# A change to a kernel

A Trainium2 kernel in Tile for eight cores. Each change is traced through the code before it is run; then its result is given, and at the end why.

## The inputs

From the reference program:

~~~python
kernel_name = 'mk_flamingo_gated_d1_seqx_r4_ed6da2'
~~~

The reference program's inputs, by name, type and shape, before any split over the cores:

~~~text
x: bfloat16 [8, 512, 512]
ctx_2048: bfloat16 [8, 1601, 512]
g_xattn: bfloat16 [1]
g_ffn: bfloat16 [1]
L0_xattn_wq: bfloat16 [512, 512]
L0_xattn_bq: bfloat16 [512]
L0_xattn_wkv: bfloat16 [1024, 512]
L0_xattn_bkv: bfloat16 [1024]
L0_xattn_wp: bfloat16 [512, 512]
L0_xattn_bp: bfloat16 [512]
L0_ffn_gate_w: bfloat16 [32, 512]
L0_ffn_gate_bias: bfloat16 [32]
L0_ffn_w1: bfloat16 [32, 512, 256]
L0_ffn_w2: bfloat16 [32, 256, 512]
L0_ffn_w3: bfloat16 [32, 512, 256]
L0_ffn_shared_gate: bfloat16 [512, 512]
L0_ffn_shared_up: bfloat16 [512, 512]
L0_ffn_shared_down: bfloat16 [512, 512]
~~~

## The kernel

This version passes the check below. Parts that the changes do not touch are left out, as marked.

~~~python
import numpy as np
import concourse.bass as bass
import concourse.tile as tile
from concourse import mybir
BF = mybir.dt.bfloat16
F16 = mybir.dt.float16
F32 = mybir.dt.float32
I32 = mybir.dt.int32
U32 = mybir.dt.uint32
ALU = mybir.AluOpType
ACTF = mybir.ActivationFunctionType
AX = mybir.AxisListType
PSUM = bass.MemoryType.PSUM
GROUPS = [list(range(8))]
MAGIC = 12582912.0
M = 1601
MT = 13
LAST = M - 12 * 128
# ... lines 19 to 24 stand in the diff
    return {
        "x": (ALLAX, None, None),
        "ctx_2048": (ALLAX, None, None),
        "L0_ffn_w1": (ALLAX, None, None),
        "L0_ffn_w2": (ALLAX, None, None),
        "L0_ffn_w3": (ALLAX, None, None),
    }
def mrows(i):
    return 128 if i < 12 else LAST
def kernel(tc, ins, outs):
# ... lines 35 to 41 stand in the diff
    wk_cm = tc.tile_pool(name="wk", bufs=2)
    wk = wk_cm.__enter__()
    sm_cm = tc.tile_pool(name="sm", bufs=4)
    sm = sm_cm.__enter__()
    att_cm = tc.tile_pool(name="att", bufs=1)
    att = att_cm.__enter__()
    ap_cm = tc.tile_pool(name="ap", bufs=2, reuse_waits="tile")
    ap = ap_cm.__enter__()
    hd_cm = tc.tile_pool(name="hd", bufs=1)
    hd = hd_cm.__enter__()
# ... lines 52 to 65 left out
    A.dma_start(out=wq[:, 0, :], in_=wqin[:, 0, :])
# ... lines 67 to 76 left out
    with nc.allow_non_contiguous_dma(reason="bias columns"):
        A.dma_start(out=bqc[:], in_=ins["L0_xattn_bq"][:].rearrange("(t p) -> p t", p=128))
    with nc.allow_non_contiguous_dma(reason="last row"):
        SY.dma_start(out=ctxT[:, :, 1600:1601], in_=cin[1600:1601, :].rearrange("o (k p) -> p k o", p=128))
    bvb = cst.tile([128, 512], BF, name="bvb")
    SY.dma_start(out=bvb[:], in_=ins["L0_xattn_bkv"][512:1024].unsqueeze(0).to_broadcast([128, 512]))
    SY.dma_start(out=gg[:, 0:1], in_=ins["g_xattn"][:].unsqueeze(0).to_broadcast([128, 1]))
    SY.dma_start(out=gg[:, 1:2], in_=ins["g_ffn"][:].unsqueeze(0).to_broadcast([128, 1]))
    bpb = cst.tile([128, 512], BF, name="bpb")
    SY.dma_start(out=bpb[:], in_=ins["L0_xattn_bp"][:].unsqueeze(0).to_broadcast([128, 512]))
    gbb = cst.tile([128, 32], BF, name="gbb")
    SY.dma_start(out=gbb[:], in_=ins["L0_ffn_gate_bias"][:].unsqueeze(0).to_broadcast([128, 32]))
# ... lines 89 to 95 left out
    A.activation(warm[:], nshift[:], ACTF.Exp)
    magic = cst.tile([128, 1], F32, name="magic")
    V.memset(magic[:], MAGIC)
    Di = cst.tile([128, 128], I32, name="Di")
    G.iota(Di[:], pattern=[[1, 128]], base=0, channel_multiplier=-1)
    mhalf = cst.tile([128, 1], F32, name="mhalf")
    G.memset(mhalf[:], -0.5)
# ... lines 103 to 105 left out
    V.tensor_single_scalar(ident[:], D[:], 0.0, op=ALU.is_equal)
    ident32 = cst.tile([128, 128], F32, name="ident32")
    V.tensor_copy(ident32[:], ident[:])
    ones32 = cst.tile([128, 128], F32, name="ones32")
    G.memset(ones32[:], 1.0)
    tri = cst.tile([128, 128], BF, name="tri")
    ones = cst.tile([128, 128], BF, name="ones")
    it32i = cst.tile([128, 32], I32, name="it32i")
    G.iota(it32i[:], pattern=[[1, 32]], base=0, channel_multiplier=0)
    it32 = cst.tile([128, 32], F32, name="it32")
    rowi = cst.tile([128, 1], I32, name="rowi")
    G.iota(rowi[:], pattern=[[0, 1]], base=0, channel_multiplier=1)
    rowf = cst.tile([128, 1], F32, name="rowf")
    zt = cst.tile([128, RW], BF, name="zt")
    dup = cst.tile([128, 2, 2, 2, 32], F32, name="dup")
    for pp_ in range(2):
        V.tensor_copy(dup[:, pp_], ident32[:, 64 * pp_:64 * pp_ + 64].rearrange("x (a d) -> x a d", d=32).unsqueeze(2).to_broadcast([128, 2, 2, 32]))
    lowi = cst.tile([128, 1], I32, name="lowi")
# ... lines 124 to 129 left out
    tg = cst.tile([128, 2], F32, name="tg")
    tgfh = cst.tile([128, 1], F32, name="tgfh")
    dloc = nc.dram_tensor("dloc", [32 * 128, RW], BF)
# ... lines 133 to 148 left out
    def run(*gens):
        gens = list(gens)
        while gens:
            for gn in list(gens):
                try:
                    next(gn)
                except StopIteration:
                    gens.remove(gn)
    def g_stats(src, tagp, res):
        st = sm.tile([128, 6], F32, name="st", tag="st" + tagp)
        V.bn_stats(st[:], src)
        yield
        mv = sm.tile([128, 2], F32, name="mv", tag="mv" + tagp)
        V.bn_aggr(mv[:], st[:])
        yield
        ve = sm.tile([128, 1], F32, name="ve", tag="ve" + tagp)
        V.tensor_single_scalar(ve[:], mv[:, 1:2], 1e-5, op=ALU.add)
        rstd = sm.tile([128, 1], F32, name="rstd", tag="rs" + tagp)
        G.tensor_tensor(out=rstd[:], in0=ve[:], in1=mhalf[:], op=ALU.pow)
        yield
        res["ln"] = (mv, rstd)
    def layer_stats(src, tagp):
        r = {}
        run(g_stats(src, tagp, r))
        return r["ln"]
    def round_clamp(src, inv, dst, eng):
        r1 = wk.tile([128, 512], F32, name="r1", tag="r1")
        if eng is A:
            A.activation(r1[:], src, ACTF.Identity, scale=inv, bias=magic[:])
        else:
            eng.tensor_scalar(out=r1[:], in0=src, scalar1=inv, scalar2=MAGIC, op0=ALU.mult, op1=ALU.add)
        V.tensor_scalar(out=dst, in0=r1[:], scalar1=-MAGIC, scalar2=127.0, op0=ALU.add, op1=ALU.min)
    def g_quant(src, tagp, res):
        am = sm.tile([128, 1], F32, name="am", tag="am" + tagp)
        V.tensor_reduce(out=am[:], in_=src, axis=AX.X, op=ALU.max, apply_absolute_value=True)
        yield
        V.tensor_single_scalar(am[:], am[:], 127.0 * 1e-8, op=ALU.max)
        yield
        inv = sm.tile([128, 1], F32, name="inv", tag="inv" + tagp)
        V.reciprocal(inv[:], am[:])
        yield
        V.tensor_single_scalar(inv[:], inv[:], 127.0, op=ALU.mult)
        s = sm.tile([128, 1], F32, name="s", tag="s" + tagp)
        V.tensor_single_scalar(s[:], am[:], 1.0 / 127.0, op=ALU.mult)
        yield
        res["q"] = (s, inv)
    def quant_scale(src, tagp):
        r = {}
        run(g_quant(src, tagp, r))
        return r["q"]
    def weight_scale(wt, o0, o1, s, inv, tagp):
        n = o1 - o0
        am = sm.tile([128, n], F32, name="am", tag="wam" + tagp, bufs=1)
        for o in range(o0, o1):
            V.tensor_reduce(out=am[:, o - o0:o - o0 + 1], in_=wt[:, o, :], axis=AX.X, op=ALU.max, apply_absolute_value=True)
            yield
        sh = sm.tile([128, n], BF, name="wsh", tag="wsh" + tagp, bufs=1)
        lo = sm.tile([128, n], F32, name="wlo", tag="wlo" + tagp, bufs=1)
        r = sm.tile([128, n], F32, name="wr", tag="wr" + tagp, bufs=1)
        V.tensor_single_scalar(s, am[:], 1.0 / 127.0, op=ALU.mult)
        yield
        for it in range(2):
            V.tensor_copy(sh[:], s)
            yield
            V.tensor_tensor(out=lo[:], in0=s, in1=sh[:], op=ALU.subtract)
            yield
            V.scalar_tensor_tensor(out=r[:], in0=sh[:], scalar=-127.0, in1=am[:], op0=ALU.mult, op1=ALU.add)
            yield
            V.scalar_tensor_tensor(out=r[:], in0=lo[:], scalar=-127.0, in1=r[:], op0=ALU.mult, op1=ALU.add)
            yield
            if it == 0:
                V.scalar_tensor_tensor(out=s, in0=r[:], scalar=1.0 / 127.0, in1=s, op0=ALU.mult, op1=ALU.add)
                yield
        V.tensor_single_scalar(am[:], am[:], 127.0 * 1e-8, op=ALU.max)
        yield
        V.tensor_single_scalar(s, s, 1e-8, op=ALU.max)
        yield
        f = sm.tile([128, n], F32, name="wf", tag="wf" + tagp, bufs=1)
        V.scalar_tensor_tensor(out=f[:], in0=am[:], scalar=-(2.0 ** -25), in1=r[:], op0=ALU.mult, op1=ALU.is_gt)
        yield
        V.tensor_single_scalar(r[:], r[:], 0.0, op=ALU.not_equal)
        yield
        V.scalar_tensor_tensor(out=f[:], in0=f[:], scalar=-2.0, in1=r[:], op0=ALU.mult, op1=ALU.add)
        yield
        V.tensor_scalar(out=f[:], in0=f[:], scalar1=2.0 ** -21, scalar2=1.0, op0=ALU.mult, op1=ALU.add)
        yield
        V.reciprocal(inv, am[:])
        yield
        V.scalar_tensor_tensor(out=inv, in0=inv, scalar=127.0, in1=f[:], op0=ALU.mult, op1=ALU.mult)
        yield
    q2 = att.tile([128, 8, 512], F16, name="q2")
    KT2 = att.tile([128, 8, MT * 128], F16, name="KT2", tag="KT2")
    Va = att.tile([128, MT, 16, 33], F16, name="Va", tag="Va")
    xqT = att.tile([128, 4, 512], BF, name="xqT", tag="xqT")
    sxb = att.tile([128, 512], F32, name="sxb")
    wpT = cst.tile([128, 4, 512], BF, name="wpT")
    swp = cst.tile([128, 512], F32, name="swp")
    gwT = cst.tile([128, 4, 32], F32, name="gwT")
# ... lines 247 to 251 left out
    osb = [None] * 4
    base = cst.tile([128, 4, 512], F32, name="base")
    selb = cst.tile([128, 4, 32], BF, name="selb")
    ps_cm = tc.tile_pool(name="ps", bufs=2, space=PSUM)
    ps = ps_cm.__enter__()
    pS_cm = tc.tile_pool(name="pS", bufs=2, space=PSUM)
    pS = pS_cm.__enter__()
    pA_cm = tc.tile_pool(name="pA", bufs=2, space=PSUM)
    pA = pA_cm.__enter__()
    def transpose4(src_fn, dst, rows=128, eng=None, clamp=False):
        pt = ps.tile([128, 4, 128], src_fn(0).dtype, name="pt", tag="m")
        for k in range(4):
            T.transpose(pt[:, k, :rows], src_fn(k), ident[:rows, :rows])
        if clamp:
            V.tensor_single_scalar(dst, pt[:, :, :rows], -127.0, op=ALU.max)
        elif eng is A:
            A.copy(dst, pt[:, :, :rows])
        else:
            V.tensor_copy(dst, pt[:, :, :rows])
    def bcast_row(s, dst, scalar=None):
        sdg = sm.tile([128, 128], F32, name="sdiag", tag="sdiag", bufs=2)
        V.tensor_single_scalar(sdg[:], ident32[:], s, op=ALU.mult)
        psx = ps.tile([128, 128], F32, name="psx", tag="m")
        T.matmul(psx[:], ones32[:], sdg[:], start=True, stop=True)
        if scalar is None:
            V.tensor_copy(dst, psx[:])
        else:
            V.tensor_single_scalar(dst, psx[:], scalar, op=ALU.mult)
    pre = {}
    def wq_pre(o0, o1, eng):
        yield from weight_scale(wq, o0, o1, swq[:, o0:o1, 0], invq[:, o0:o1], "q%d" % o0)
        for o in range(o0, o1):
            wqd = wk.tile([128, 512], BF, name="wqd", tag="wqd%d" % o, bufs=1)
            round_clamp(wq[:, o, :], invq[:, o:o + 1], wqd[:], eng)
# ... lines 286 to 291 stand in the diff
            T.transpose(pt[:, k, :], wqd[:, k * 128:(k + 1) * 128], ident[:])
        V.tensor_single_scalar(wqT[:, :, o * 128:(o + 1) * 128], pt[:], -127.0, op=ALU.max)
        if o:
            return
        dup_cols(wq0[:], wqT[:, :, 0:128])
        pd = ps.tile([128, 2, 2], F32, name="pd", tag="m")
        for pr in range(2):
            T.matmul(pd[:, pr, :], dup[:, pr].rearrange("x a r d -> x (a r d)"), swq[:, o, :], start=True, stop=True)
        V.tensor_copy(sb2[:, 2 * o:2 * o + 2, :], pd[:])
    def wp_pre():
        yield from weight_scale(wp, 0, 4, swpc[:], invp[:], "p")
        for o in range(4):
            wpd = wk.tile([128, 512], BF, name="wpd", tag="wqd%d" % o, bufs=1)
            round_clamp(wp[:, o, :], invp[:, o:o + 1], wpd[:], G)
# ... lines 306 to 311 stand in the diff
    def x_pre(t, eng):
        r = {}
        yield from g_stats(xs[:, t, :], "x", r)
        mv, rstd = r["ln"]
        xn = wk.tile([128, 512], F32, name="xn", tag="xn")
        V.tensor_scalar(out=xn[:], in0=xs[:, t, :], scalar1=mv[:, 0:1], scalar2=rstd[:], op0=ALU.subtract, op1=ALU.mult)
        yield
        yield from g_quant(xn[:], "x", r)
        s, inv = r["q"]
        xq = wk.tile([128, 512], BF, name="xq", tag="xq", bufs=3)
# ... lines 322 to 327 stand in the diff
    def dup_cols(dst, src):
        dv = dst.rearrange("p k (h r d) -> p k h r d", r=2, d=32)
        for r in range(2):
            V.tensor_copy(dv[:, :, :, r, :], src.rearrange("p k (h d) -> p k h d", d=32))
    def q_dup(pr, t0, t1):
        n = (t1 - t0) * 128
# ... lines 334 to 340 stand in the diff
        V.scalar_tensor_tensor(out=qf[:, :n], in0=qh[:, :n], scalar=nlow[:], in1=qf[:, :n], op0=ALU.mult, op1=ALU.add)
        V.tensor_single_scalar(q2[:, pr, t0 * 128:t1 * 128], qf[:, :n], sb2[:, pr, 1:2], op=ALU.add)
    def q_proj(g, t0, t1):
        n = (t1 - t0) * 128
# ... lines 345 to 351 stand in the diff
        V.scalar_tensor_tensor(out=qh[:, 1, :n], in0=qf[:, :n], scalar=swq[:, g, 1:2], in1=qh[:, 0, :n], op0=ALU.add, op1=ALU.subtract)
        for h in range(4):
            for r in range(2):
                p0 = 64 * (h % 2) + 32 * r
                SY.dma_start(out=q2[p0:p0 + 32, 2 * g + h // 2, t0 * 128:t1 * 128], in_=qh[32 * h:32 * h + 32, r, :n])
    def k_dup(pr, c):
        n = 512 if c < 3 else LAST
        pk = ps.tile([128, 512], F32, name="pk", tag="m")
        for k in range(4):
            T.matmul(pk[:, :n], wk0[:, k, pr * 128:(pr + 1) * 128], ctxT[:, k, c * 512:c * 512 + n], start=(k == 0), stop=(k == 3))
        V.tensor_copy(KT2[:, pr, c * 512:c * 512 + n], pk[:, :n])
    ktg = {}
    def k_proj(g, c):
        n = 512 if c < 3 else LAST
        if c == 0:
            ktg[g] = att.tile([128, MT * 128], F16, name="KTg", tag="KTg", bufs=1)
        pk = ps.tile([128, 512], F32, name="pk", tag="m")
        for k in range(4):
            T.matmul(pk[:, :n], wkvT[:, k, g * 128:(g + 1) * 128], ctxT[:, k, c * 512:c * 512 + n], start=(k == 0), stop=(k == 3))
        V.tensor_copy(ktg[g][:, c * 512:c * 512 + n], pk[:, :n])
# ... lines 372 to 376 left out
    def v_proj(g, c):
        mts = list(range(c * 4, min(c * 4 + 4, MT)))
        r = 128 if c < 3 else LAST
        pv = ps.tile([128, 4, 128], F32, name="pv", tag="m")
        for j, i in enumerate(mts):
            for k in range(4):
                T.matmul(pv[:r, j, :], ctxT[:, k, i * 128:i * 128 + r], wkvT[:, k, 512 + g * 128:512 + (g + 1) * 128], start=(k == 0), stop=(k == 3))
        n = len(mts)
        (A.copy if g == 0 else V.tensor_copy)(Va[:r, c * 4:c * 4 + n, g * 4:g * 4 + 4, 0:32], pv[:r, 0:n, :].rearrange("p j (h d) -> p j h d", d=32))
    SCALE = 1.0 / float(np.sqrt(32.0))
    side = []
    done = set()
    def add(tag, fn, *args):
        side.append((tag, fn, args))
    def pop():
        if side:
            tag, fn, args = side.pop(0)
            fn(*args)
            done.add(tag)
    def need(*tags):
        for tag in tags:
            while tag not in done:
                assert side, tag
                pop()
    def base_prep():
        tbp = wk.tile([128, 512], F32, name="tbp", tag="xn")
        V.tensor_single_scalar(tbp[:], bpb[:], tg[:, 0:1], op=ALU.mult)
        for t in range(4):
            V.tensor_tensor(out=base[:, t, :], in0=xs[:, t, :], in1=tbp[:], op=ALU.add)
    mw = {}
    def gw_prep():
        transpose4(lambda k: gw[:, k * 128:(k + 1) * 128], gwT[:], rows=32)
    def expert_weights():
        hd_cm.__exit__(None, None, None)
        mw["cm"] = tc.tile_pool(name="mw", bufs=1)
        pool = mw["cm"].__enter__()
# ... lines 413 to 420 left out
    def ffn_weights():
        sh["sg"] = att.tile([128, 4, 512], BF, name="sg", tag="xqT")
        sh["su"] = att.tile([128, 4, 512], BF, name="su", tag="wqT")
        sh["sd"] = cst.tile([128, 4, 512], BF, name="sd")
        for n in ("sg", "su", "sd"):
            SY.dma_start(out=sh[n][:], in_=ins["L0_ffn_shared_" + {"sg": "gate", "su": "up", "sd": "down"}[n]].rearrange("(t p) c -> p t c", p=128))
    sh = {}
    def run_(fn, *a):
        run(fn(*a))
    pt = ps.tile([128, 4, 128], BF, name="pt", tag="m")
    for k in range(4):
        T.transpose(pt[:, k, :], wkv[:, k * 128:(k + 1) * 128], ident[:])
    wd = wk0[:].rearrange("p k (h r d) -> p k h r d", r=2, d=32)
    for r in range(2):
        A.copy(wd[:, :, :, r, :], pt[:].rearrange("p k (h d) -> p k h d", d=32))
    for i in range(4):
        transpose4(lambda k: ctx[:, i, k * 128:(k + 1) * 128], ctxT[:, :, i * 128:(i + 1) * 128], eng=A)
    run(x_pre(0, A), wq_pre(0, 1, A))
    G.memset(Va[:, :, :, 32:33], 1.0)
    x_prep(0)
    wq_prep(0)
    k_dup(0, 0)
# ... lines 443 to 462 stand in the diff
        add("", k_proj, g, 0)
        add("", k_proj, g, 1)
        add("", wq_prep, g)
        add("", k_proj, g, 2)
        add("kd%d" % g, k_proj, g, 3)
        add("q%d0" % g, q_proj, g, 0, 4)
        for c in range(4):
# ... lines 470 to 478 stand in the diff
    add("mw", expert_weights)
    add("late", late_consts)
    def qtag(g, qt):
        if g == 0:
            return "q01" if qt else None
        return "q%d0" % g
    units = []
    for g, qt in ((0, 0), (0, 1), (0, 2), (0, 3), (1, 0), (1, 1), (2, 0), (2, 1), (3, 0), (3, 1), (1, 2), (2, 2), (3, 2), (1, 3), (2, 3), (3, 3)):
        for c in range(4):
            for pair in range(2):
                units.append((g, qt, c, pair))
    avs = {}
    avn = {}
    live = {}
    def unit_S(u):
        g, qt, c, pair = u
        if c == 0 and pair == 0 and qtag(g, qt):
            need(qtag(g, qt))
        if g or c:
            need("kd%d" % g if g else "k0%d" % c)
        mts = list(range(c * 4, min(c * 4 + 4, MT)))
        r = 128 if c < 3 else LAST
        S = pS.tile([128, 2, 512], F32, name="S", tag="S")
        for j, mi in enumerate(mts):
            for a in range(2):
                T.matmul(S[:r, a, j * 128:(j + 1) * 128], KT2[64 * a:64 * a + 64, 2 * g + pair, mi * 128:mi * 128 + r],
                         q2[64 * a:64 * a + 64, 2 * g + pair, qt * 128:(qt + 1) * 128], start=True, stop=True, skip_group_check=True)
        live[u] = S
    def unit_exp(u):
        g, qt, c, pair = u
# ... lines 509 to 511 left out
        P = ap.tile([128, 2, 512], F16, name="P", tag="P", bufs=NP)
        A.activation(P[:r, :, :n], S[:r, :, :n], ACTF.Exp, scale=SCALE, bias=nshift[:r, :])
        live[u] = P
    def unit_AV(u):
        g, qt, c, pair = u
        need("v%d%d" % (g, c))
        mts = list(range(c * 4, min(c * 4 + 4, MT)))
        r = 128 if c < 3 else LAST
        if c == 0 and pair == 0:
            avs[(g, qt)] = pA.tile([128, 4, 33], F32, name="av", tag="av")
        av = avs[(g, qt)]
        P = live.pop(u)
        for a in range(2):
            h = pair * 2 + a
            for j, mi in enumerate(mts):
                T.matmul(av[:, h, :], P[:r, a, j * 128:(j + 1) * 128], Va[:r, mi, g * 4 + h, :], start=(c == 0 and pair == 0 and a == 0 and j == 0),
                         stop=(mi == MT - 1), skip_group_check=True)
        if c == 3 and pair == 1:
            if osb[qt] is None:
                osb[qt] = ap.tile([128, 512], F32, name="osb", tag="osb%d" % qt, bufs=1)
            rz = sm.tile([128, 4], F32, name="rz", tag="rz")
            V.reciprocal(rz[:], av[:, :, 32])
            V.tensor_tensor(out=osb[qt][:, g * 128:(g + 1) * 128].rearrange("p (h d) -> p h d", d=32), in0=av[:, :, 0:32],
# ... lines 535 to 694 stand in the diff
        unit_exp(units[n])
        unit_exp(units[n + 1])
        if n + 2 < NU:
            unit_S(units[n + 2])
            unit_S(units[n + 3])
# ... lines 700 to 715 stand in the diff
    moe = ap
    w1, w2, w3 = mw["w"]
    big = att.tile([128, 3, 8, RW], BF, name="big", tag="KT2")
    big2 = att.tile([128, 8, RW], BF, name="big2", tag="Va")
    recv = [big[:, 0], big[:, 1], big[:, 2], big2[:]]
    pM_cm = tc.tile_pool(name="pM", bufs=1, space=PSUM)
    pM = pM_cm.__enter__()
    pc = pM.tile([128, 32], F32, name="pc", tag="c")
    for u in range(4):
        T.matmul(pc[:], ones[:], selb[:, u, :], start=(u == 0), stop=(u == 3))
# ... lines 726 to 728 left out
    with tc.collective(replica_groups=GROUPS, shared_outs=[call[:]] + recv, sems=5) as cc:
        cc.remote_dma_broadcast_einops(call[:], cnt[:], remote_sem=cc.sems[0], rearrange="R p S f -> S p R f")
        dv = dloc[:, :].rearrange("(s i j) h -> i s j h", s=8, i=4)
# ... lines 732 to 739 left out
        V.tensor_tensor(out=bs[:, b, :], in0=bs[:, b - 1, :], in1=call[:, b - 1, :], op=ALU.add)
    bt8 = cst.tile([128, 8], F32, name="bt8")
    V.tensor_single_scalar(bt8[:], it32[:, 0:8], 8.0, op=ALU.mult)
    dump = cst.tile([128, 1], F32, name="dump")
    V.tensor_single_scalar(dump[:], rowf[:], 4096.0, op=ALU.add)
    for i in range(4):
        S8 = moe.tile([128, 8, 128], BF, name="S8", tag="row", bufs=1)
        for b in range(8):
            V.tensor_single_scalar(S8[:, b, :], D[:], bs[:, b, i:i + 1], op=ALU.is_equal)
        px = pM.tile([128, 4, 128], F32, name="px", tag="px")
        for ht in range(4):
            for b in range(8):
                T.matmul(px[:, ht, :], recv[i][:, b, ht * 128:(ht + 1) * 128], S8[:, b, :], start=(b == 0), stop=(b == 7))
        bo = sm.tile([128, 8], F32, name="bo", tag="bo")
        V.tensor_tensor(out=bo[:], in0=recv[i][:, :, 516], in1=bt8[:], op=ALU.mult)
        V.tensor_tensor(out=recv[i][:, :, 514], in0=recv[i][:, :, 514], in1=bo[:], op=ALU.add)
        pm = pM.tile([128, 8], F32, name="pm", tag="pm")
        for b in range(8):
            T.matmul(pm[:], S8[:, b, :], recv[i][:, b, 512:520], start=(b == 0), stop=(b == 7))
        xe = moe.tile([128, 4, 128], BF, name="xe", tag="hT0", bufs=1)
        V.tensor_copy(xe[:], px[:])
# ... lines 761 to 763 left out
        V.tensor_tensor(out=wgt[:], in0=meta[:, 0:1], in1=meta[:, 1:2], op=ALU.add)
        tk = sm.tile([128, 1], F32, name="tk", tag="tk")
        V.scalar_tensor_tensor(out=tk[:], in0=meta[:, 2:3], scalar=64.0, in1=meta[:, 3:4], op0=ALU.mult, op1=ALU.add)
        V.tensor_tensor(out=tk[:], in0=tk[:], in1=dump[:], op=ALU.subtract)
        V.scalar_tensor_tensor(out=tk[:], in0=tk[:], scalar=meta[:, 4:5], in1=dump[:], op0=ALU.mult, op1=ALU.add)
        tki = sm.tile([128, 1], I32, name="tki", tag="tki")
        V.tensor_copy(tki[:], tk[:])
        ph = pM.tile([128, 4, 128], F32, name="ph", tag="ph")
        for f in range(2):
            for k in range(4):
                T.matmul(ph[:, f, :], w1[:, i, k, f * 128:(f + 1) * 128], xe[:, k, :], start=(k == 0), stop=(k == 3))
        for f in range(2):
            for k in range(4):
                T.matmul(ph[:, 2 + f, :], w3[:, i, k, f * 128:(f + 1) * 128], xe[:, k, :], start=(k == 0), stop=(k == 3))
        eth = moe.tile([128, 2, 128], F32, name="eth", tag="th", bufs=1)
        A.activation(eth[:], ph[:, 0:2, :], ACTF.Tanh, scale=0.5)
        esl = moe.tile([128, 2, 128], F32, name="esl", tag="g1", bufs=1)
        V.scalar_tensor_tensor(out=esl[:], in0=eth[:], scalar=1.0, in1=ph[:, 0:2, :], op0=ALU.add, op1=ALU.mult)
        eg = moe.tile([128, 2, 128], BF, name="eg", tag="gt")
        V.tensor_tensor(out=eg[:], in0=ph[:, 2:4, :], in1=esl[:], op=ALU.mult)
        pob = pM.tile([128, 512], F32, name="pob", tag="pob")
        for f in range(2):
            T.matmul(pob[:], eg[:, f, :], w2[:, i, f, :], start=(f == 0), stop=(f == 1))
        ob = moe.tile([128, 512], BF, name="ob", tag="P", bufs=NP)
        V.tensor_single_scalar(ob[:], pob[:], wgt[:], op=ALU.mult)
        G.indirect_dma_start(out=zloc[:, :], out_offset=bass.IndirectOffsetOnAxis(ap=tki[:, 0:1], axis=0), in_=ob[:], in_offset=None,
# ... lines 790 to 793 left out
    fin = [ap.tile([128, 512], BF, name="fin%d" % t, tag="osb%d" % t, bufs=1) for t in range(4)]
# ... lines 795 to 800 left out
    for t in range(4):
        pz = pM.tile([128, 512], F32, name="pz", tag="pob")
        for b in range(8):
            T.matmul(pz[:], ident[:], zr[t][:, b, :], start=(b == 0), stop=(b == 7))
        V.tensor_tensor(out=fin[t][:], in0=pz[:], in1=base[:, t, :], op=ALU.add)
# ... lines 806 to 818 left out
~~~

## The check

Each version is built for the chip and then run in the instruction-level simulator with its race detector on. The run must end, and the outputs must be finite and agree with the reference within bounds. A version can fail by a data race, a semaphore race, a deadlock, NaN or inf, wrong values, a read of memory that it has not written, or a refusal by the build. The simulator fills memory that was never written with NaN and refuses most reads of bytes that still belong to an earlier tile. Tile gives a tile its slot at its first write; tiles of one tag take their slots in the order in which the code first writes them, while other ready work may be reordered; a deadlock over slots is found when the kernel is built.

## Change 1, to the kernel above

~~~diff
--- before.py
+++ after.py
@@ -19,6 +19,8 @@
 RW = 520
 NP = 6
 LAG = 3
+BG = 3
+TW = 4
 SHIFT = 10.0
 ALLAX = ("core_a", "core_b", "hbm")
 def input_shard_spec():
@@ -35,7 +37,7 @@
     nc = tc.nc
     V, A, G, T, SY = nc.vector, nc.scalar, nc.gpsimd, nc.tensor, nc.sync
     out = outs[0]
-    ms_cm = tc.manual_schedule(engines={mybir.EngineType.PE, mybir.EngineType.Activation, mybir.EngineType.SP, mybir.EngineType.DVE, mybir.EngineType.Pool})
+    ms_cm = tc.manual_schedule()
     ms_cm.__enter__()
     cst_cm = tc.tile_pool(name="cst", bufs=1)
     cst = cst_cm.__enter__()
@@ -286,6 +288,8 @@
             pre["wq", o] = wqd
             yield
     def wq_prep(o):
+        if o:
+            bg_done("pwq")
         wqd = pre["wq", o]
         pt = ps.tile([128, 4, 128], BF, name="pt", tag="m")
         for k in range(4):
@@ -306,6 +310,7 @@
             pre["wp", o] = wpd
             yield
     def wp_prep(o):
+        bg_done("pwp")
         wpd = pre["wp", o]
         transpose4(lambda k: wpd[:, k * 128:(k + 1) * 128], wpT[:, :, o * 128:(o + 1) * 128], clamp=True)
         bcast_row(swpc[:, o:o + 1], swp[:, o * 128:(o + 1) * 128], tg[:, 0:1])
@@ -322,6 +327,8 @@
         round_clamp(xn[:], inv[:], xq[:], eng)
         pre["x", t] = (s, xq)
     def x_prep(t):
+        if t:
+            bg_done("px%d" % t)
         s, xq = pre["x", t]
         transpose4(lambda k: xq[:, k * 128:(k + 1) * 128], xqT[:, :, t * 128:(t + 1) * 128], clamp=True)
         bcast_row(s[:], sxb[:, t * 128:(t + 1) * 128])
@@ -334,7 +341,7 @@
         pq = ps.tile([128, 512], F32, name="pq", tag="m")
         for k in range(4):
             T.matmul(pq[:, :n], wq0[:, k, pr * 128:(pr + 1) * 128], xqT[:, k, t0 * 128:t1 * 128], start=(k == 0), stop=(k == 3))
-        qf = wk.tile([128, 512], F32, name="qf", tag="xn")
+        qf = wk.tile([128, 512], F32, name="qf", tag="qf", bufs=1)
         V.scalar_tensor_tensor(out=qf[:, :n], in0=pq[:, :n], scalar=sb2[:, pr, 0:1], in1=sxb[:, t0 * 128:t1 * 128], op0=ALU.mult, op1=ALU.mult)
         qh = wk.tile([128, 512], F16, name="qh", tag="qh")
         V.tensor_single_scalar(qh[:, :n], qf[:, :n], sb2[:, pr, 1:2], op=ALU.add)
@@ -345,7 +352,7 @@
         pq = ps.tile([128, 512], F32, name="pq", tag="m")
         for k in range(4):
             T.matmul(pq[:, :n], wqT[:, k, g * 128:(g + 1) * 128], xqT[:, k, t0 * 128:t1 * 128], start=(k == 0), stop=(k == 3))
-        qf = wk.tile([128, 512], F32, name="qf", tag="xn")
+        qf = wk.tile([128, 512], F32, name="qf", tag="qf", bufs=1)
         V.scalar_tensor_tensor(out=qf[:, :n], in0=pq[:, :n], scalar=swq[:, g, 0:1], in1=sxb[:, t0 * 128:t1 * 128], op0=ALU.mult, op1=ALU.mult)
         qh = wk.tile([128, 2, 512], F16, name="qh", tag="qh2")
         V.tensor_single_scalar(qh[:, 0, :n], qf[:, :n], swq[:, g, 1:2], op=ALU.add)
@@ -443,20 +450,37 @@
     q_dup(0, 0, 1)
     q_dup(1, 0, 1)
     k_dup(1, 0)
-    ms_cm.__exit__(None, None, None)
-    ms_cm = tc.manual_schedule(engines={mybir.EngineType.PE, mybir.EngineType.Activation, mybir.EngineType.SP})
-    ms_cm.__enter__()
-    run(x_pre(1, G), x_pre(2, G))
+    bgs = []
+    def bg(tag, gn):
+        bgs.append([tag, gn])
+    def bg_step(n, only=None):
+        for ent in list(bgs):
+            if only is not None and ent[0] not in only:
+                continue
+            if ent[0].startswith("tail") and any(e[0].startswith("tail") and e is not ent for e in bgs[:bgs.index(ent)]):
+                continue
+            for _ in range(n):
+                try:
+                    next(ent[1])
+                except StopIteration:
+                    bgs.remove(ent)
+                    done.add(ent[0])
+                    break
+    def bg_done(*tags):
+        while any(e[0] in tags for e in bgs):
+            bg_step(1, tags)
+    bg("px1", x_pre(1, G))
+    bg("px2", x_pre(2, G))
     add("v00", v_proj, 0, 0)
     for c in range(1, 4):
         add("kk", k_dup, 0, c)
         add("k0%d" % c, k_dup, 1, c)
         add("v0%d" % c, v_proj, 0, c)
-    add("", run_, x_pre, 3, G)
     add("", x_prep, 1)
     add("", x_prep, 2)
-    add("", run_, wq_pre, 1, 4, G)
+    add("", bg, "px3", x_pre(3, G))
     add("", x_prep, 3)
+    add("", bg, "pwq", wq_pre(1, 4, G))
     add("", q_dup, 0, 1, 4)
     add("q01", q_dup, 1, 1, 4)
     for g in range(1, 4):
@@ -470,9 +494,10 @@
             add("v%d%d" % (g, c), v_proj, g, c)
         if g == 1:
             add("", tg_prep)
-            add("", run_, wp_pre)
             add("base", base_prep)
             add("gw", gw_prep)
+        if g == 3:
+            add("", bg, "pwp", wp_pre())
     for o in range(4):
         add("wp%d" % o, wp_prep, o)
     add("ffnw", ffn_weights)
@@ -535,160 +560,204 @@
                             in1=rz[:].unsqueeze(2).to_broadcast([128, 4, 32]), op=ALU.mult)
             V.tensor_tensor(out=osb[qt][:, g * 128:(g + 1) * 128], in0=osb[qt][:, g * 128:(g + 1) * 128], in1=bvb[:, g * 128:(g + 1) * 128], op=ALU.add)
     pid = G.partition_id()
+    zs = {}
     def tail(t):
-        z = {}
-        def s1():
-            s, inv = quant_scale(osb[t][:], "o")
-            z["s"] = s
-            oq = ap.tile([128, 512], BF, name="oq", tag="oq")
-            round_clamp(osb[t][:], inv[:], oq[:], V)
-            z["oq"] = oq
-        def s2():
-            oq = z["oq"]
-            z["oqT"] = ap.tile([128, 4, 128], BF, name="oqT", tag="oqT")
-            transpose4(lambda k: oq[:, k * 128:(k + 1) * 128], z["oqT"][:], clamp=True)
-        def s3():
-            po = ps.tile([128, 512], F32, name="po", tag="m")
+        z = zs[t] = {}
+        yield from g_quant(osb[t][:], "o", z)
+        s, inv = z["q"]
+        z["s"] = s
+        oq = ap.tile([128, 512], BF, name="oq", tag="oq")
+        round_clamp(osb[t][:], inv[:], oq[:], V)
+        z["oq"] = oq
+        for _ in range(TW):
+            yield
+        oq = z["oq"]
+        z["oqT"] = ap.tile([128, 4, 128], BF, name="oqT", tag="oqT")
+        transpose4(lambda k: oq[:, k * 128:(k + 1) * 128], z["oqT"][:], clamp=True)
+        yield
+        for _ in range(TW):
+            yield
+        po = ps.tile([128, 512], F32, name="po", tag="m")
+        for k in range(4):
+            T.matmul(po[:], z["oqT"][:, k, :], wpT[:, k, :], start=(k == 0), stop=(k == 3))
+        xt = wk.tile([128, 512], F32, name="xt", tag="xn")
+        V.scalar_tensor_tensor(out=xt[:], in0=po[:], scalar=z["s"][:], in1=swp[:], op0=ALU.mult, op1=ALU.mult)
+        yield
+        x1 = base[:, t, :]
+        V.tensor_tensor(out=x1, in0=xt[:], in1=x1, op=ALU.add)
+        yield
+        z["x1"] = x1
+        yield from g_stats(x1, "h", z)
+        mv, rstd = z["ln"]
+        row = ap.tile([128, 4, RW], BF, name="row", tag="row", bufs=1)
+        h32 = ap.tile([128, 512], F32, name="h32", tag="h32", bufs=1)
+        V.tensor_scalar(out=h32[:], in0=z["x1"], scalar1=mv[:, 0:1], scalar2=rstd[:], op0=ALU.subtract, op1=ALU.mult)
+        yield
+        V.tensor_copy(row[:, 0, 0:512], h32[:])
+        yield
+        for k in range(1, 4):
+            G.tensor_copy(row[:, k, 0:512], row[:, 0, 0:512])
+            yield
+        ph = ps.tile([128, 4, 128], F32, name="ph", tag="m")
+        for k in range(4):
+            T.transpose(ph[:, k, :], h32[:, k * 128:(k + 1) * 128], ident32[:])
+        hT32 = ap.tile([128, 4, 128], F32, name="hT32", tag="hT32", bufs=1)
+        V.tensor_copy(hT32[:], ph[:])
+        yield
+        z["row"], z["hT32"] = row, hT32
+        for _ in range(TW):
+            yield
+        hT = ap.tile([128, 4, 128], BF, name="hT", tag="hT%d" % t, bufs=1)
+        G.tensor_copy(hT[:], z["hT32"][:])
+        yield
+        z["hT"] = hT
+        pg = ps.tile([128, 32], F32, name="pg", tag="m")
+        for k in range(4):
+            T.matmul(pg[:], z["hT32"][:, k, :], gwT[:, k, :], start=(k == 0), stop=(k == 3))
+        sc = sm.tile([128, 32], F32, name="sc", tag="sc")
+        V.tensor_copy(sc[:], pg[:])
+        yield
+        z["sc"] = sc
+        sc = z["sc"]
+        A.activation(sc[:], sc[:], ACTF.Tanh, scale=0.5)
+        yield
+        sc = z["sc"]
+        V.tensor_scalar(out=sc[:], in0=sc[:], scalar1=0.5, scalar2=0.5, op0=ALU.mult, op1=ALU.add)
+        yield
+        scb = sm.tile([128, 32], F32, name="scb", tag="scb")
+        V.tensor_tensor(out=scb[:], in0=sc[:], in1=gbb[:], op=ALU.add)
+        yield
+        srt = sm.tile([128, 4, 8], F32, name="srt", tag="srt")
+        for gi in range(4):
+            V.max(out=srt[:, gi, :], in_=scb[:, gi * 8:(gi + 1) * 8])
+        gs = sm.tile([128, 8], F32, name="gs", tag="gs")
+        V.memset(gs[:], -3.0e38)
+        yield
+        V.tensor_tensor(out=gs[:, 0:4], in0=srt[:, :, 0], in1=srt[:, :, 1], op=ALU.add)
+        yield
+        gsr = sm.tile([128, 8], F32, name="gsr", tag="gsr")
+        V.max(out=gsr[:], in_=gs[:])
+        yield
+        gix = sm.tile([128, 8], U32, name="gix", tag="gix")
+        V.max_index(out=gix[:], in_max=gsr[:], in_values=gs[:])
+        yield
+        gixf = sm.tile([128, 2], F32, name="gixf", tag="gixf")
+        V.tensor_copy(gixf[:], gix[:, 0:2])
+        yield
+        gm = sm.tile([128, 2, 4], F32, name="gm", tag="gm")
+        V.tensor_tensor(out=gm[:], in0=it32[:, 0:4].unsqueeze(1).to_broadcast([128, 2, 4]), in1=gixf[:].unsqueeze(2).to_broadcast([128, 2, 4]), op=ALU.is_equal)
+        yield
+        gmask = sm.tile([128, 4], F32, name="gmask", tag="gmask")
+        V.tensor_tensor(out=gmask[:], in0=gm[:, 0, :], in1=gm[:, 1, :], op=ALU.add)
+        yield
+        tmp = sm.tile([128, 32], F32, name="tmp", tag="tmp")
+        V.tensor_tensor(out=tmp[:].rearrange("p (g e) -> p g e", e=8), in0=scb[:].rearrange("p (g e) -> p g e", e=8), in1=gmask[:].unsqueeze(2).to_broadcast([128, 4, 8]), op=ALU.mult)
+        yield
+        tv = sm.tile([128, 8], F32, name="tv", tag="tv")
+        V.max(out=tv[:], in_=tmp[:])
+        yield
+        tix = sm.tile([128, 8], U32, name="tix", tag="tix")
+        V.max_index(out=tix[:], in_max=tv[:], in_values=tmp[:])
+        yield
+        tixf = sm.tile([128, 4], F32, name="tixf", tag="tixf")
+        V.tensor_copy(tixf[:], tix[:, 0:4])
+        yield
+        oh = sm.tile([128, 4, 32], F32, name="oh", tag="oh", bufs=2)
+        V.tensor_tensor(out=oh[:], in0=it32[:].unsqueeze(1).to_broadcast([128, 4, 32]), in1=tixf[:].unsqueeze(2).to_broadcast([128, 4, 32]), op=ALU.is_equal)
+        yield
+        V.tensor_reduce(out=selb[:, t, :], in_=oh[:].rearrange("p k e -> p e k"), axis=AX.X, op=ALU.max)
+        yield
+        z["oh"], z["tixf"] = oh, tixf
+        for _ in range(TW):
+            yield
+        oh, sc = z["oh"], z["sc"]
+        pp = ps.tile([128, 32], F32, name="pp", tag="m")
+        for u in range(t + 1):
+            T.matmul(pp[:], tri[:] if u == t else ones[:], selb[:, u, :], start=(u == 0), stop=(u == t))
+        pk = sm.tile([128, 4, 32], F32, name="pk2", tag="pk2", bufs=2)
+        V.tensor_tensor(out=pk[:], in0=oh[:], in1=pp[:].unsqueeze(1).to_broadcast([128, 4, 32]), op=ALU.mult)
+        yield
+        lp = sm.tile([128, 4], F32, name="lp", tag="lp")
+        V.tensor_reduce(out=lp[:], in_=pk[:], axis=AX.X, op=ALU.add)
+        yield
+        bad = sm.tile([128, 4], F32, name="bad", tag="bad")
+        V.tensor_scalar(out=bad[:], in0=lp[:], scalar1=127.5, scalar2=1.0e6, op0=ALU.is_gt, op1=ALU.mult)
+        yield
+        V.tensor_tensor(out=lp[:], in0=lp[:], in1=bad[:], op=ALU.add)
+        yield
+        slot = sm.tile([128, 4], I32, name="slot", tag="slot")
+        V.scalar_tensor_tensor(out=slot[:], in0=z["tixf"][:], scalar=128.0, in1=lp[:], op0=ALU.mult, op1=ALU.add)
+        yield
+        z["slot"] = slot
+        ww = sm.tile([128, 4, 32], F32, name="ww", tag="ww", bufs=2)
+        V.tensor_tensor(out=ww[:], in0=oh[:], in1=sc[:].unsqueeze(1).to_broadcast([128, 4, 32]), op=ALU.mult)
+        yield
+        wts = sm.tile([128, 4], F32, name="wts", tag="wts")
+        V.tensor_reduce(out=wts[:], in_=ww[:], axis=AX.X, op=ALU.add)
+        yield
+        wsum = sm.tile([128, 1], F32, name="wsum", tag="wsum")
+        V.tensor_reduce(out=wsum[:], in_=wts[:], axis=AX.X, op=ALU.add)
+        yield
+        V.tensor_single_scalar(wsum[:], wsum[:], 1e-20, op=ALU.add)
+        yield
+        V.reciprocal(wsum[:], wsum[:])
+        yield
+        V.tensor_tensor(out=wsum[:], in0=wsum[:], in1=tg[:, 1:2], op=ALU.mult)
+        yield
+        V.tensor_single_scalar(wts[:], wts[:], wsum[:], op=ALU.mult)
+        yield
+        row = z["row"]
+        V.tensor_copy(row[:, :, 512], wts[:])
+        yield
+        V.tensor_tensor(out=row[:, :, 513], in0=wts[:], in1=row[:, :, 512], op=ALU.subtract)
+        yield
+        G.memset(row[:, :, 514:515], float(t * 2))
+        yield
+        G.tensor_copy(row[:, :, 515], rowf[:].to_broadcast([128, 4]))
+        yield
+        G.memset(row[:, :, 516:517], 1.0)
+        yield
+        G.memset(row[:, :, 517:RW], 0.0)
+        yield
+        for k in range(4):
+            G.indirect_dma_start(out=dloc[:, :], out_offset=bass.IndirectOffsetOnAxis(ap=slot[:, k:k + 1], axis=0), in_=row[:, k, :], in_offset=None,
+                                 bounds_check=4095, oob_is_err=False)
+            yield
+    def shared(t):
+        z = zs[t]
+        p1 = ps.tile([128, 4, 128], F32, name="p1", tag="m")
+        for f in range(4):
             for k in range(4):
-                T.matmul(po[:], z["oqT"][:, k, :], wpT[:, k, :], start=(k == 0), stop=(k == 3))
-            xt = wk.tile([128, 512], F32, name="xt", tag="xn")
-            V.scalar_tensor_tensor(out=xt[:], in0=po[:], scalar=z["s"][:], in1=swp[:], op0=ALU.mult, op1=ALU.mult)
-            x1 = base[:, t, :]
-            V.tensor_tensor(out=x1, in0=xt[:], in1=x1, op=ALU.add)
-            z["x1"] = x1
-            z["ln"] = layer_stats(x1, "h")
-        def s4():
-            mv, rstd = z["ln"]
-            row = ap.tile([128, 4, RW], BF, name="row", tag="row", bufs=1)
-            h32 = ap.tile([128, 512], F32, name="h32", tag="h32", bufs=1)
-            V.tensor_scalar(out=h32[:], in0=z["x1"], scalar1=mv[:, 0:1], scalar2=rstd[:], op0=ALU.subtract, op1=ALU.mult)
-            V.tensor_copy(row[:, 0, 0:512], h32[:])
-            for k in range(1, 4):
-                G.tensor_copy(row[:, k, 0:512], row[:, 0, 0:512])
-            ph = ps.tile([128, 4, 128], F32, name="ph", tag="m")
+                T.matmul(p1[:, f, :], sh["sg"][:, k, f * 128:(f + 1) * 128], z["hT"][:, k, :], start=(k == 0), stop=(k == 3))
+        g1 = ap.tile([128, 4, 128], F32, name="g1", tag="g1", bufs=1)
+        V.tensor_copy(g1[:], p1[:])
+        yield
+        z["g1"] = g1
+        th = ap.tile([128, 4, 128], F32, name="th", tag="th", bufs=1)
+        A.activation(th[:], z["g1"][:], ACTF.Tanh, scale=0.5)
+        yield
+        V.scalar_tensor_tensor(out=th[:], in0=th[:], scalar=1.0, in1=z["g1"][:], op0=ALU.add, op1=ALU.mult)
+        yield
+        z["sl"] = th
+        p2 = ps.tile([128, 4, 128], F32, name="p2", tag="m")
+        for f in range(4):
             for k in range(4):
-                T.transpose(ph[:, k, :], h32[:, k * 128:(k + 1) * 128], ident32[:])
-            hT32 = ap.tile([128, 4, 128], F32, name="hT32", tag="hT32", bufs=1)
-            V.tensor_copy(hT32[:], ph[:])
-            z["row"], z["hT32"] = row, hT32
-        def s5():
-            hT = ap.tile([128, 4, 128], BF, name="hT", tag="hT%d" % t, bufs=1)
-            G.tensor_copy(hT[:], z["hT32"][:])
-            z["hT"] = hT
-            pg = ps.tile([128, 32], F32, name="pg", tag="m")
-            for k in range(4):
-                T.matmul(pg[:], z["hT32"][:, k, :], gwT[:, k, :], start=(k == 0), stop=(k == 3))
-            sc = sm.tile([128, 32], F32, name="sc", tag="sc")
-            V.tensor_copy(sc[:], pg[:])
-            z["sc"] = sc
-        def s6():
-            sc = z["sc"]
-            A.activation(sc[:], sc[:], ACTF.Tanh, scale=0.5)
-        def s7():
-            sc = z["sc"]
-            V.tensor_scalar(out=sc[:], in0=sc[:], scalar1=0.5, scalar2=0.5, op0=ALU.mult, op1=ALU.add)
-            scb = sm.tile([128, 32], F32, name="scb", tag="scb")
-            V.tensor_tensor(out=scb[:], in0=sc[:], in1=gbb[:], op=ALU.add)
-            srt = sm.tile([128, 4, 8], F32, name="srt", tag="srt")
-            for gi in range(4):
-                V.max(out=srt[:, gi, :], in_=scb[:, gi * 8:(gi + 1) * 8])
-            gs = sm.tile([128, 8], F32, name="gs", tag="gs")
-            V.memset(gs[:], -3.0e38)
-            V.tensor_tensor(out=gs[:, 0:4], in0=srt[:, :, 0], in1=srt[:, :, 1], op=ALU.add)
-            gsr = sm.tile([128, 8], F32, name="gsr", tag="gsr")
-            V.max(out=gsr[:], in_=gs[:])
-            gix = sm.tile([128, 8], U32, name="gix", tag="gix")
-            V.max_index(out=gix[:], in_max=gsr[:], in_values=gs[:])
-            gixf = sm.tile([128, 2], F32, name="gixf", tag="gixf")
-            V.tensor_copy(gixf[:], gix[:, 0:2])
-            gm = sm.tile([128, 2, 4], F32, name="gm", tag="gm")
-            V.tensor_tensor(out=gm[:], in0=it32[:, 0:4].unsqueeze(1).to_broadcast([128, 2, 4]), in1=gixf[:].unsqueeze(2).to_broadcast([128, 2, 4]), op=ALU.is_equal)
-            gmask = sm.tile([128, 4], F32, name="gmask", tag="gmask")
-            V.tensor_tensor(out=gmask[:], in0=gm[:, 0, :], in1=gm[:, 1, :], op=ALU.add)
-            tmp = sm.tile([128, 32], F32, name="tmp", tag="tmp")
-            V.tensor_tensor(out=tmp[:].rearrange("p (g e) -> p g e", e=8), in0=scb[:].rearrange("p (g e) -> p g e", e=8), in1=gmask[:].unsqueeze(2).to_broadcast([128, 4, 8]), op=ALU.mult)
-            tv = sm.tile([128, 8], F32, name="tv", tag="tv")
-            V.max(out=tv[:], in_=tmp[:])
-            tix = sm.tile([128, 8], U32, name="tix", tag="tix")
-            V.max_index(out=tix[:], in_max=tv[:], in_values=tmp[:])
-            tixf = sm.tile([128, 4], F32, name="tixf", tag="tixf")
-            V.tensor_copy(tixf[:], tix[:, 0:4])
-            oh = sm.tile([128, 4, 32], F32, name="oh", tag="oh", bufs=2)
-            V.tensor_tensor(out=oh[:], in0=it32[:].unsqueeze(1).to_broadcast([128, 4, 32]), in1=tixf[:].unsqueeze(2).to_broadcast([128, 4, 32]), op=ALU.is_equal)
-            V.tensor_reduce(out=selb[:, t, :], in_=oh[:].rearrange("p k e -> p e k"), axis=AX.X, op=ALU.max)
-            z["oh"], z["tixf"] = oh, tixf
-        def s8():
-            oh, sc = z["oh"], z["sc"]
-            pp = ps.tile([128, 32], F32, name="pp", tag="m")
-            for u in range(t + 1):
-                T.matmul(pp[:], tri[:] if u == t else ones[:], selb[:, u, :], start=(u == 0), stop=(u == t))
-            pk = sm.tile([128, 4, 32], F32, name="pk2", tag="pk2", bufs=2)
-            V.tensor_tensor(out=pk[:], in0=oh[:], in1=pp[:].unsqueeze(1).to_broadcast([128, 4, 32]), op=ALU.mult)
-            lp = sm.tile([128, 4], F32, name="lp", tag="lp")
-            V.tensor_reduce(out=lp[:], in_=pk[:], axis=AX.X, op=ALU.add)
-            bad = sm.tile([128, 4], F32, name="bad", tag="bad")
-            V.tensor_scalar(out=bad[:], in0=lp[:], scalar1=127.5, scalar2=1.0e6, op0=ALU.is_gt, op1=ALU.mult)
-            V.tensor_tensor(out=lp[:], in0=lp[:], in1=bad[:], op=ALU.add)
-            slot = sm.tile([128, 4], I32, name="slot", tag="slot")
-            V.scalar_tensor_tensor(out=slot[:], in0=z["tixf"][:], scalar=128.0, in1=lp[:], op0=ALU.mult, op1=ALU.add)
-            z["slot"] = slot
-            ww = sm.tile([128, 4, 32], F32, name="ww", tag="ww", bufs=2)
-            V.tensor_tensor(out=ww[:], in0=oh[:], in1=sc[:].unsqueeze(1).to_broadcast([128, 4, 32]), op=ALU.mult)
-            wts = sm.tile([128, 4], F32, name="wts", tag="wts")
-            V.tensor_reduce(out=wts[:], in_=ww[:], axis=AX.X, op=ALU.add)
-            wsum = sm.tile([128, 1], F32, name="wsum", tag="wsum")
-            V.tensor_reduce(out=wsum[:], in_=wts[:], axis=AX.X, op=ALU.add)
-            V.tensor_single_scalar(wsum[:], wsum[:], 1e-20, op=ALU.add)
-            V.reciprocal(wsum[:], wsum[:])
-            V.tensor_tensor(out=wsum[:], in0=wsum[:], in1=tg[:, 1:2], op=ALU.mult)
-            V.tensor_single_scalar(wts[:], wts[:], wsum[:], op=ALU.mult)
-            row = z["row"]
-            V.tensor_copy(row[:, :, 512], wts[:])
-            V.tensor_tensor(out=row[:, :, 513], in0=wts[:], in1=row[:, :, 512], op=ALU.subtract)
-            G.memset(row[:, :, 514:515], float(t * 2))
-            G.tensor_copy(row[:, :, 515], rowf[:].to_broadcast([128, 4]))
-            G.memset(row[:, :, 516:517], 1.0)
-            G.memset(row[:, :, 517:RW], 0.0)
-            for k in range(4):
-                G.indirect_dma_start(out=dloc[:, :], out_offset=bass.IndirectOffsetOnAxis(ap=slot[:, k:k + 1], axis=0), in_=row[:, k, :], in_offset=None,
-                                     bounds_check=4095, oob_is_err=False)
-        def s9():
-            p1 = ps.tile([128, 4, 128], F32, name="p1", tag="m")
-            for f in range(4):
-                for k in range(4):
-                    T.matmul(p1[:, f, :], sh["sg"][:, k, f * 128:(f + 1) * 128], z["hT"][:, k, :], start=(k == 0), stop=(k == 3))
-            g1 = ap.tile([128, 4, 128], F32, name="g1", tag="g1", bufs=1)
-            V.tensor_copy(g1[:], p1[:])
-            z["g1"] = g1
-        def s10():
-            th = ap.tile([128, 4, 128], F32, name="th", tag="th", bufs=1)
-            A.activation(th[:], z["g1"][:], ACTF.Tanh, scale=0.5)
-            V.scalar_tensor_tensor(out=th[:], in0=th[:], scalar=1.0, in1=z["g1"][:], op0=ALU.add, op1=ALU.mult)
-            z["sl"] = th
-        def s11():
-            p2 = ps.tile([128, 4, 128], F32, name="p2", tag="m")
-            for f in range(4):
-                for k in range(4):
-                    T.matmul(p2[:, f, :], sh["su"][:, k, f * 128:(f + 1) * 128], z["hT"][:, k, :], start=(k == 0), stop=(k == 3))
-            gt = ap.tile([128, 4, 128], BF, name="gt", tag="gt")
-            V.tensor_tensor(out=gt[:], in0=p2[:], in1=z["sl"][:], op=ALU.mult)
-            z["gt"] = gt
-        def s12():
-            p3 = ps.tile([128, 512], F32, name="p3", tag="m")
-            for f in range(4):
-                T.matmul(p3[:], z["gt"][:, f, :], sh["sd"][:, f, :], start=(f == 0), stop=(f == 3))
-            V.scalar_tensor_tensor(out=base[:, t, :], in0=p3[:], scalar=tgfh[:], in1=z["x1"], op0=ALU.mult, op1=ALU.add)
-        return [s1, s2, s3, s4, s5, s6, s7, s8, s9, s10, s11, s12]
+                T.matmul(p2[:, f, :], sh["su"][:, k, f * 128:(f + 1) * 128], z["hT"][:, k, :], start=(k == 0), stop=(k == 3))
+        gt = ap.tile([128, 4, 128], BF, name="gt", tag="gt")
+        V.tensor_tensor(out=gt[:], in0=p2[:], in1=z["sl"][:], op=ALU.mult)
+        yield
+        z["gt"] = gt
+        p3 = ps.tile([128, 512], F32, name="p3", tag="m")
+        for f in range(4):
+            T.matmul(p3[:], z["gt"][:, f, :], sh["sd"][:, f, :], start=(f == 0), stop=(f == 3))
+        V.scalar_tensor_tensor(out=base[:, t, :], in0=p3[:], scalar=tgfh[:], in1=z["x1"], op0=ALU.mult, op1=ALU.add)
+        yield
     NU = len(units)
-    sharedq = []
     def after_AV(u):
         g, qt, c, pair = u
         if (g, c, pair) == (3, 3, 1) and qt < 3:
             need("late")
-            st = tail(qt)
-            for f in st[:8]:
-                add("t", f)
-            sharedq.extend(st[8:])
+            bg("tail%d" % qt, tail(qt))
     unit_S(units[0])
     unit_S(units[1])
     for n in range(0, NU, 2):
@@ -700,16 +769,19 @@
         for m in (n, n + 1):
             unit_AV(units[m])
             after_AV(units[m])
+        bg_step(BG)
         pop()
+        bg_step(BG)
         if n < 80:
             pop()
     while side:
         pop()
-    st = tail(3)
-    for f in st[:8]:
-        f()
-    for f in sharedq + st[8:]:
-        f()
+    while bgs:
+        bg_step(1)
+    for _ in tail(3):
+        pass
+    for t in range(4):
+        run(shared(t))
     ms_cm.__exit__(None, None, None)
     pA_cm.__exit__(None, None, None)
     pS_cm.__exit__(None, None, None)
~~~

### Trace

1. The diff, in order.
- Constants `BG = 3`, `TW = 4`.
- `tc.manual_schedule()` without an engine list. The later exit and re-entry with PE, Activation and SP only is gone, so DVE and Pool now also keep code order up to the final exit.
- `wq_prep`, `wp_prep`, `x_prep` call `bg_done`.
- `qf` in `q_dup` and `q_proj` moves from tag "xn" (2 bufs) to "qf" (`bufs=1`).
- `bgs`, `bg`, `bg_step`, `bg_done` are new. px1, px2, px3, pwq and pwp become background generators, and pwp moves from g == 1 to g == 3.
- `tail` becomes one generator for the old s1..s8, and `shared(t)` holds s9..s12.
- The main loop gains two `bg_step(BG)`. The ending drains `bgs`, then runs tail(3), then shared(0..3).

2. Does fixed order create a slot cycle? If every engine follows code order, the code read top to bottom is a valid execution, as far as the slots of a tag go, unless a tile's first write comes while all slots of its tag hold tiles with accesses still to come in the code. So each tag needs its live tiles counted at each generator interleaving.

3. Tag "xn", 2 bufs. x_pre(0) ends before the loop. px1 and px2 interleave: each writes `xn` after its stats and reads it in `g_quant` and `round_clamp`, so two are live at once. Who else writes "xn" meanwhile? The side list in front of x_prep(2) holds only v_proj, k_dup and x_prep(1), which use psum. `base_prep` (`tbp`) comes at g == 1, after x_prep(3) forced px3 out. The tails' `xt` comes later still, one tail at a time. The most live is two, which fits.

4. Tag "qf", 1 buf. q_dup writes `qf`, updates it, and its last reader writes `q2`, with no yield inside. q_proj reads it last for `qh[:, 1]`. One tile is live, and the next waits only on earlier DVE work.

5. Tag "xq", 3 bufs. Tile 0 is read by x_prep(0) before px1 starts; 1 and 2 are pending; 3 comes after both were consumed. At most two are pending. The sm "x" tags have four slots, and the `s` held for x_prep number at most two.

6. Tags "wqd0".."wqd3", 1 buf each, are shared by wq_pre and wp_pre. This is the sharpest place: pwp writes `wpd` into wqd1..3, which may go only after wq_prep(1..3) have transposed theirs. The order is: pwq added after x_prep(3); wq_prep(g) in loop trip g; pwp added in trip g == 3 under `if g == 3:`, after that trip's `add("", wq_prep, g)`. `pop` takes `side.pop(0)`, so wq_prep(3) is emitted before pwp is even in `bgs`. wqd0 was read by wq_prep(0) before the loop. At the old g == 1 position this would have been a cycle; the move closes it. Calling `wp_pre()` early executes nothing before its first `next`.

7. Is the prepared data there before its reader? `x_prep(t)` with t > 0 calls `bg_done("px%d" % t)`, which loops `bg_step(1, tags)` until the entry is removed at StopIteration, after `pre["x", t]` is set. px3 is registered before x_prep(3) pops. wq_prep(1) drains all of pwq, giving `pre["wq", 1..3]`, and `invq` and `swq` with it. wp_prep(0) drains pwp. x_prep(0) and wq_prep(0) skip the call, which matters because `bg_done` is defined later than those calls. `dup_cols` and `bgs` are closure names bound before use.

8. weight_scale tags have `bufs=1` with suffixes "q0", "q1", "p", each used once. "r1" has two slots and round_clamp has no yield inside. "wsh" and its siblings cannot collide.

9. PSUM tag "m", 2 bufs. In `tail`, is a psum tile held over a yield? `transpose4` evacuates at once; `po` is read by the `xt` write, `ph` by `hT32`, `pg` by `sc`, `pp` by `pk`, each before the next yield. In `shared`, p1, p2 and p3 are each evacuated before the yield. No psum tile crosses a yield. Banks are ps 2, pS 2×2, pA 2: eight, unchanged.

10. bg_step by hand. With tail0 and tail1 in `bgs`, tail1 meets `any(...)` over `bgs[:1]` and is skipped. When tail0 ends it is removed, and the copied list continues to tail1, which now has nothing in front. So tails never overlap. "row", "h32" and "hT32" with `bufs=1` are then safe: tail0's last access of `row` is its fourth indirect DMA, before tail1 writes `row`. "hT%d" is per t and stays live to shared(t); nothing takes "hT0" until `xe`, after the shared runs. `oq` and `oqT` are consumed inside one tail.

11. When do tails start? Unit (3, 0, 3, 1) is index 71, loop trip n = 70. `need("late")` pops everything up to "late", so wp_prep (hence pwp), base_prep, tg_prep, ffnw and mw are all emitted first. osb[0] has all four g by then, since its last write is in that same unit_AV before `after_AV`. Later tails come with (3, 1), (3, 2), in order. tail(3) runs after units, `side` and `bgs` are empty.

12. `expert_weights` exits pool hd. Could a background generator still read an hd tile? wp_prep(0..3) precede it in the list and drained pwp, and px and pwq are gone. The members of hd are in left-out lines; the generators that read raw weights are finished in any case.

13. Deferred results. `shared(t)` reads `z["hT"]` and `z["x1"]`, and writes `base[:, t, :]` from x1 in place, as the old s12 did. tail(t+1) touches only its own base slice. In `pp`, tail t reads `selb[:, u]` for u ≤ t, and tails finish in order, so those are written. `z["q"]` and `z["ln"]` are set by g_quant and g_stats under those keys. g1, th and gt are used serially. `sg` and `su` took xqT and wqT slots after the last q_proj and wq_prep; shared runs long after.

14. Does DVE or Pool order conflict with ScalarE or SP? unit_S(n+2) waits on exp(n), emitted earlier; `av` has two slots and its DVE readers precede the next-but-one. Pool work is copies, memsets and indirect DMAs, all waiting on earlier code. KTg with `bufs=1` is rewritten after reads in left-out lines 372 to 376, not visible.

15. New operands: none. Engines and shapes of moved instructions are the same; `G.tensor_copy` and `G.tensor_scalar` stay on SBUF, in keeping with the Trainium skill's PSUM page, where GpSimd cannot touch PSUM. Space grows by one [128, 512] F32 tile, 2048 B per partition; the total cannot be formed from printed lines. Whether `manual_schedule()` without engines means all engines is not shown; either reading keeps dependencies tracked.

16. Weighing. No fault was found. The riskiest access is pwp's write into wqd1..3, closed by `if g == 3:` behind wq_prep(3); next comes "xn", closed by the new "qf" tag. What remains is an unseen slot cycle, or space. The forecast is a pass, with a build-time slot deadlock as the likeliest alternative.

Verdict before the run: it passes the check (chance of passing: 82 in 100).

### Result

The version passed the check.

## Why change 1 passed

A near version deadlocked:

~~~text
concourse.bass_interp.DeadlockException: Deadlock detected!
Tile big_3961 (needed by I-3975, InstRemoteDMABroadcastHostgenTriggerAnt from kernel.py::797) is waiting for a slot of tag 'KT2' of pool 'att' (bufs=1); all of that tag's slots are held by KT2_193.
Tile big2_3962 (needed by I-3975, InstRemoteDMABroadcastHostgenTriggerAnt from kernel.py::797) is waiting for a slot of tag 'Va' of pool 'att' (bufs=1); all of that tag's slots are held by Va_194.
Tile wpd_1342 (needed by I-1345, InstTensorScalarPtr from kernel.py::182) is waiting for a slot of tag 'wqd3' of pool 'wk' (bufs=1); all of that tag's slots are held by wqd_812.
[cut]
~~~

From that version to this one:

~~~diff
--- before.py
+++ after.py
@@ -342,5 +342,5 @@
         for k in range(4):
             T.matmul(pq[:, :n], wq0[:, k, pr * 128:(pr + 1) * 128], xqT[:, k, t0 * 128:t1 * 128], start=(k == 0), stop=(k == 3))
-        qf = wk.tile([128, 512], F32, name="qf", tag="xn")
+        qf = wk.tile([128, 512], F32, name="qf", tag="qf", bufs=1)
         V.scalar_tensor_tensor(out=qf[:, :n], in0=pq[:, :n], scalar=sb2[:, pr, 0:1], in1=sxb[:, t0 * 128:t1 * 128], op0=ALU.mult, op1=ALU.mult)
         qh = wk.tile([128, 512], F16, name="qh", tag="qh")
@@ -353,5 +353,5 @@
         for k in range(4):
             T.matmul(pq[:, :n], wqT[:, k, g * 128:(g + 1) * 128], xqT[:, k, t0 * 128:t1 * 128], start=(k == 0), stop=(k == 3))
-        qf = wk.tile([128, 512], F32, name="qf", tag="xn")
+        qf = wk.tile([128, 512], F32, name="qf", tag="qf", bufs=1)
         V.scalar_tensor_tensor(out=qf[:, :n], in0=pq[:, :n], scalar=swq[:, g, 0:1], in1=sxb[:, t0 * 128:t1 * 128], op0=ALU.mult, op1=ALU.mult)
         qh = wk.tile([128, 2, 512], F16, name="qh", tag="qh2")
@@ -458,4 +458,6 @@
             if only is not None and ent[0] not in only:
                 continue
+            if ent[0].startswith("tail") and any(e[0].startswith("tail") and e is not ent for e in bgs[:bgs.index(ent)]):
+                continue
             for _ in range(n):
                 try:
@@ -493,7 +495,8 @@
         if g == 1:
             add("", tg_prep)
-            add("", bg, "pwp", wp_pre())
             add("base", base_prep)
             add("gw", gw_prep)
+        if g == 3:
+            add("", bg, "pwp", wp_pre())
     for o in range(4):
         add("wp%d" % o, wp_prep, o)
@@ -778,5 +781,6 @@
     for _ in tail(3):
         pass
-    run(*[shared(t) for t in range(4)])
+    for t in range(4):
+        run(shared(t))
     ms_cm.__exit__(None, None, None)
     pA_cm.__exit__(None, None, None)
~~~

The easiest place to break was the one-slot tags "wqd1" to "wqd3", shared by `wq_pre` and `wp_pre`. With every engine in code order, `wpd` may be written only after `wq_prep` of the same index has transposed `wqd`. The line that keeps this is `add("", bg, "pwp", wp_pre())` under `if g == 3:`, behind that trip's `add("", wq_prep, g)` in a list popped from the front.

The near version put the entry that registers `pwp` at g == 1, in front of wq_prep(2) and wq_prep(3) in the list. Its message says `wpd_1342` waits for tag 'wqd3', held by `wqd_812`: the `wpd` write stands in front of wq_prep(3), the later reader that would free the slot. The `big` and `big2` lines, waiting on KT2 and Va, are likely consequences, since attention could not finish.

Two of the other differences close similar risks, which the shown part of the message does not name: the `startswith("tail")` skip, which keeps one-slot "row", "h32" and "hT32" with one tail; and the serial `run(shared(t))`, which keeps "g1" and "th" with one `shared`. The "qf" tag closes no slot cycle in the printed order: q_dup and q_proj are emitted only before `px1` is registered or after x_prep(3) has finished `px3`, so no x_pre generator holds an "xn" slot then. The message shows the rule at work: a tile waits while all slots of its tag are held by an earlier tile.

The trace in hindsight. The forecast was right. Step 6 decided it: it named the wqd tags, the pop order and the deadlock at the old g == 1 position, which the near version's message confirms for wqd3. Steps 3, 10 and 13 close the "xn", tail and shared risks. Two remarks are off, without effect on the verdict: step 14's list of Pool work leaves out the `pow` in `g_stats` and the `tensor_scalar` in `round_clamp`, and step 16 says that the "qf" tag closes the "xn" risk, though the order given in step 3 already keeps q_dup and q_proj away from live x_pre tiles. Recounted: at most two live "xn" tiles in two slots; unit (3, 0, 3, 1) is index 71, in trip n = 70; PSUM banks 2 + 4 + 2 = 8. Steps 12 and 14 left the hd members and KTg's readers open because those lines are left out, and step 15 left space and the meaning of `manual_schedule()` open. The pass settles that this version builds within space and without a slot cycle; a chip run was not run.

To carry over. When work moves into background generators under a fixed engine order, check for every one-slot tag shared by two generators that the new write is emitted only after the old tile's last access, whether by where the new generator is registered or by a skip in `bg_step`.
